# A change to a kernel

A Trainium2 kernel in raw Bass. Each change is traced through the code before it is run; then its result is given, and at the end why.

## The inputs

The reference program's inputs, by name, type and shape:

~~~text
x: float32 [6250, 256]
src: int32 [100000]
dst: int32 [100000]
edge_attr_4: float32 [100000, 4]
edge_attr_8: float32 [100000, 8]
node_vec1: float32 [6250, 1]
L0_gnn_W_gc: float32 [256, 256]
L0_gnn_b_gc: float32 [256]
L0_gnn_W_res: float32 [256, 256]
L0_gnn_b_res: float32 [256]
L0_gnn_Wg: float32 [256, 64]
L0_gnn_bg: float32 [64]
L0_gnn_w1: float32 [64, 256, 512]
L0_gnn_b1: float32 [64, 512]
L0_gnn_w2: float32 [64, 512, 256]
L0_gnn_b2: float32 [64, 256]
L0_gnn_gamma: float32 [256]
L0_gnn_beta: float32 [256]
L1_gnn_w_neigh: float32 [256, 256]
L1_gnn_w_self: float32 [256, 256]
L1_gnn_b_self: float32 [256]
L2_gnn_W_conv: float32 [256, 128]
L2_gnn_b_conv: float32 [128]
L2_gnn_W_lin: float32 [128, 256]
L2_gnn_b_lin: float32 [256]
L3_gnn_sc_w0: float32 [64, 64]
L3_gnn_sc_w1: float32 [64, 64]
L3_gnn_lin1_w0: float32 [64, 64]
L3_gnn_lin1_w1: float32 [64, 64]
L3_gnn_fc_w1: float32 [8, 64]
L3_gnn_fc_w2: float32 [64, 256]
L3_gnn_lin2_w00: float32 [64, 64]
L3_gnn_lin2_w01: float32 [64, 64]
L3_gnn_lin2_w10: float32 [64, 64]
L3_gnn_lin2_w11: float32 [64, 64]
~~~

## The kernel

This version passes the check below. Parts that the changes do not touch are left out, as marked.

~~~python
from contextlib import ExitStack
import numpy as np
import concourse.bass as bass
from concourse import mybir
F32 = mybir.dt.float32
I32 = mybir.dt.int32
U32 = mybir.dt.uint32
BF16 = mybir.dt.bfloat16
ALU = mybir.AluOpType
ACT = mybir.ActivationFunctionType
AX_X = mybir.AxisListType.X
ds = bass.ds
N = 6250
E = 100000
D = 256
P = 125
T = N // P
Q = 128
# ... lines 19 to 24 stand in the diff
CAP = 1024
MT = -(-((2 * N + X_EXP * (Q - 1)) // Q) // 6) * 6
TOK_ROWS = MT * Q
# ... lines 28 to 34 stand in the diff
    def __call__(self, ins):
        self.n += 1
        ins.then_inc(self.sem, 1)
        self.eng.wait_ge(self.sem, self.base + self.n)
def for_tiles(eng, count, body, ahead=(), ring=2):
    def step(t, b, first, last_b):
        for lead, f in ahead:
            if last_b is None or last_b + lead < ring:
                f(t + lead, (b + lead) % ring, first and b + lead < ring)
        body(t, b, first)
# ... lines 45 to 51 left out
    if count > 2 * ring:
        with eng.Fori(1, count // ring - 1) as i:
            for b in range(ring):
                step(ring * i + b, b, False, None)
    for b in range(ring):
# ... lines 57 to 62 stand in the diff
    def __init__(self, nc, ctx, a):
        self.nc, self.a = nc, a
        def sb(name, shape, dt=F32):
            return ctx.enter_context(nc.sbuf_tensor(name, shape, dt))
        self.x = sb("x_res", [P, T, D])
        self.acc_full = sb("acc", [Q, T * 2 * D])
        self.acc = self.acc_full[0:P, :]
        self.src_w = sb("src_w", [Q, 2 * WINDOWS], I32)
        self.dst_w = sb("dst_w", [Q, 2 * WINDOWS])
# ... lines 72 to 78 stand in the diff
        self.deg_in = sb("deg_in", [P, T])
        self.ra = sb("ra", [P, T])
        self.rb = sb("rb", [P, T])
        self.rc = sb("rc", [P, T])
        self.stats = sb("stats", [P, T, 6])
        self.mv = sb("mv", [P, T, 2])
        self.rstd = sb("rstd", [P, T])
        self.nmr = sb("nmr", [P, T])
        self.eps = sb("eps", [Q, 1])
        self.bank = [ctx.enter_context(nc.psum_tensor(f"bank{i}", [Q, 512], F32)) for i in range(8)]
# ... lines 89 to 91 left out
    def phase(self, name):
        return Phase(self, name)
class Phase:
    def __init__(self, net, name):
        self.net, self.nc, self.name = net, net.nc, name
# ... lines 97 to 105 left out
    def sb(self, name, shape, dt=F32):
        return self.ctx.enter_context(self.nc.sbuf_tensor(f"{self.name}_{name}", shape, dt))
    def sem(self, name):
        sem = self.nc.alloc_semaphore(f"{self.name}_{name}")
        self.net.used.append(sem)
        return sem
    def block(self):
        return self.nc.Block()
# ... lines 114 to 120 left out
def split_node(step, dve, ids, tile, lane, whole):
# ... lines 122 to 124 left out
    step(dve.scalar_tensor_tensor(lane, tile, -float(P), lane, ALU.mult, ALU.add))
    low = whole.bitcast(F32)
    step(dve.tensor_scalar(low, lane, 0.0, None, ALU.is_lt))
    step(dve.tensor_tensor(tile, tile, low, ALU.subtract))
    step(dve.scalar_tensor_tensor(lane, low, float(P), lane, ALU.mult, ALU.add))
    step(dve.tensor_scalar(low, lane, float(P), None, ALU.is_ge))
    step(dve.tensor_tensor(tile, tile, low, ALU.add))
    step(dve.scalar_tensor_tensor(lane, low, -float(P), lane, ALU.mult, ALU.add))
def prepare(net):
    nc, a = net.nc, net.a
    COLS = 8
# ... lines 136 to 162 stand in the diff
                pool.memset(net.ones[:, :], 1.0).then_inc(s_const, 1)
# ... lines 164 to 212 stand in the diff
                                         ALU.mult, ALU.add).then_inc(s_pairs, 1)
# ... lines 214 to 258 stand in the diff
        s_own, s_own2 = ph.sem("own"), ph.sem("own2")
        with ph.block() as block:
            @block.vector
            def _(dve):
                with dve.Fori(0, T) as t:
# ... lines 264 to 269 left out
                dve.wait_ge(s_root, 1)
# ... lines 271 to 275 left out
            def _(act):
                act.wait_ge(s_var, T)
                act.activation(net.rstd[:, :], net.mv[:, :, 1], ACT.Sqrt, bias=net.eps[0:P, :]).then_inc(s_root, 1)
                factors(None, None, act, s_own, s_own2)
def node_row(view, t):
    return view[:, ds(t, 1), :].rearrange("p a d -> p (a d)")
def write_table(net, tag, table, scale, bias):
    with net.phase(tag) as ph:
        row = [ph.sb(f"row{b}", [P, D]) for b in (0, 1)]
        s_row, s_out = ph.sem("row"), [ph.sem("out0"), ph.sem("out1")]
        with ph.block() as block:
            @block.scalar
            def _(act):
                def body(t, b, first):
                    if not first:
                        act.wait_ge(s_out[b], (t - b) * 8)
                    act.activation(row[b][:, :], node_row(net.x, t), ACT.Relu, bias=bias[:, ds(t, 1)],
                                   scale=scale[:, ds(t, 1)]).then_inc(s_row, 1)
                for_tiles(act, T, body)
            @block.sync
            def _(sp):
                def body(t, b, first):
                    sp.wait_ge(s_row, t + 1)
                    sp.dma_start(table[ds(P * t, P), :], row[b][:, :]).then_inc(s_out[b], 16)
                for_tiles(sp, T, body)
                for b in (0, 1):
# ... lines 302 to 307 stand in the diff
    LEAD = 2
    with net.phase(tag) as ph:
        msg = [ph.sb(f"msg{r}", [Q, width]) for r in range(SLOTS)]
        hot = [ph.sb(f"hot{r}", [Q, P]) for r in range(SLOTS)]
        idx = [ph.sb(f"idx{g}", [Q, 4], I32) for g in range(GROUPS)]
        s_idx, s_idle = ph.sem("idx"), ph.sem("idle")
        s_msg = [ph.sem(f"msg{r}") for r in range(SLOTS)]
        s_hot, s_sum, s_add, s_clear = ph.sem("hot"), ph.sem("sum"), ph.sem("add"), ph.sem("clear")
        if clear is not None:
            zero, s_zero, s_filled = ph.sb("zero", [Q, 6 * D]), ph.sem("zero"), ph.sem("filled")
        with ph.block() as block:
            @block.gpsimd
            def _(pool):
                with pool.Fori(0, STEPS) as i:
                    for g in range(GROUPS):
                        pool.wait_ge(s_idx, GROUPS * i + g + 1)
                        carry_wait(pool, s_idle)
                        for r in range(4 * g, 4 * g + 4):
                            pool.indirect_dma_start(
                                out=msg[r][:, :], out_offset=None, in_=table[:, :],
                                in_offset=bass.IndirectOffsetOnAxis(ap=idx[g][:, r % 4:r % 4 + 1], axis=0),
                            ).then_inc(s_msg[r], 16)
            @block.vector
            def _(dve):
                def stage(i, g):
                    dve.wait_ge(s_sum, WPI * i + 2 * g + 2)
                    dve.tensor_copy(idx[g][:, :].bitcast(F32),
                                    net.src_w[:, ds(2 * WPI * i + 4 * g, 4)].bitcast(F32)).then_inc(s_idx, 1)
                    for r in range(4 * g, 4 * g + 4):
                        dve.tensor_scalar(hot[r][:, :], net.iota_i[:, 0:P],
                                          net.dst_w[:, ds(2 * WPI * i + r, 1)], None,
                                          ALU.is_equal).then_inc(s_hot, 1)
                def add(i, w):
                    tile = dve.value_load(net.win_tab[0:1, ds(WPI * i + w, 1)], min_val=0, max_val=T - 1)
# ... lines 342 to 347 stand in the diff
                        add(i, 2 * g)
                        add(i, 2 * g + 1)
                        if g + LEAD < GROUPS:
                            stage(i, g + LEAD)
                        elif not last:
                            stage(i + 1, g + LEAD - GROUPS)
                dve.memset(net.acc[:, 0:T * width], 0.0).then_inc(s_clear, 1)
# ... lines 355 to 358 left out
                with dve.Fori(0, STEPS - 1) as i:
# ... lines 360 to 362 left out
            def _(pe):
                pe.sem_inc(s_sum, WPI)
                with pe.Fori(0, STEPS) as i:
                    for w in range(WPI):
                        for r in (2 * w, 2 * w + 1):
# ... lines 368 to 374 stand in the diff
                def _(act):
                    act.activation(zero[:, :], net.iota_i[:, 0:1].broadcast_to([Q, 6 * D]), ACT.Copy,
                                   scale=0.0).then_inc(s_zero, 1)
                @block.sync
                def _(sp):
                    sp.wait_ge(s_zero, 1)
                    with sp.Fori(0, MT // 6) as g:
                        sp.dma_start(clear[ds(6 * Q * g, 6 * Q), :].rearrange("(p r) d -> p (r d)", p=Q),
                                     zero[:, :]).then_inc(s_filled, 16)
                    sp.wait_ge(s_filled, 16 * (MT // 6))
def node_stage(net, tag, chunks, load, stage, products, finish, steps=0, store=None):
    with net.phase(tag) as ph:
        rows = [ph.sb(f"rows{b}", [P, chunks * Q]) for b in (0, 1)]
        cols = [ph.sb(f"cols{b}", [Q, chunks, P]) for b in (0, 1)]
        turned, product = net.bank[0:2], net.bank[2:4]
        s_w, s_staged, s_turned, s_copied = ph.sem("w"), ph.sem("staged"), ph.sem("turned"), ph.sem("copied")
        s_product, s_finished, s_step = ph.sem("product"), ph.sem("finished"), ph.sem("step")
# ... lines 392 to 394 left out
        with ph.block() as block:
            @block.sync
            def _(sp):
                load(sp, ph, s_w)
                if store:
                    def body(t, b, first):
                        sp.wait_ge(s_finished, t + 1)
                        store(sp, t, b).then_inc(s_stored[b], 16)
                    for_tiles(sp, T, body)
                    for b in (0, 1):
                        sp.wait_ge(s_stored[b], 16 * (T // 2))
            @block.scalar
            def _(act):
                def body(t, b, first):
                    if not first:
                        act.wait_ge(s_turned, t - 1)
                    stage(act, t, rows[b]).then_inc(s_staged, 1)
                for_tiles(act, T, body)
            @block.tensor
            def _(pe):
                def turn(t, b, first):
                    pe.wait_ge(s_staged, t + 1)
                    for c in range(chunks):
                        mm = pe.transpose(turned[b][:, c * P:(c + 1) * P], rows[b][:, c * Q:(c + 1) * Q],
# ... lines 419 to 449 left out
        for name, _, pairs in items:
# ... lines 451 to 460 left out
def experts(net, buf, outb, exp_row):
    nc, a = net.nc, net.a
    xm = net.acc_view(D)
    with ExitStack() as ctx:
        def sb(name, shape, dt=F32):
            return ctx.enter_context(nc.sbuf_tensor(f"moe_{name}", shape, dt))
# ... lines 467 to 502 left out
            past, tiles_bc, start = ph.sb("past", [X_EXP, MT]), ph.sb("tiles_bc", [X_EXP, P]), ph.sb("start", [P, X_EXP])
# ... lines 504 to 507 left out
                                                       ph.sem("end"), ph.sem("past"))
            s_rows, s_diff, s_exp, s_zero = ph.sem("rows"), ph.sem("diff"), ph.sem("exp"), ph.sem("zero")
# ... lines 510 to 530 left out
                def _(act):
                    act.wait_ge(s_diff, 1)
                    act.activation(gate[:, :, 1], diff[:, :], ACT.Exp).then_inc(s_exp, 1)
# ... lines 534 to 585 left out
                def _(act):
                    def body(t, b, first):
                        if not first:
                            act.wait_ge(s_sent[b], (t - b) * 16)
                        act.activation(row[b][:, :], node_row(xm, t), ACT.Copy).then_inc(s_row, 1)
                    for_tiles(act, T, body)
                @block.vector
                def _(dve):
                    def body(t, b, first):
                        if not first:
                            dve.wait_ge(s_sent[b], (t - b) * 16)
                        dve.tensor_copy(to[b][:, :].bitcast(F32), node_row(put, t).bitcast(F32)).then_inc(s_to, 1)
                    for_tiles(dve, T, body)
# ... lines 599 to 612 left out
        with net.phase("ffn") as ph:
            R = RING = 6
            KD, KH = D // Q, HID // Q
# ... lines 616 to 628 left out
            s_turned, s_copied, s_hidden, s_gelu = ph.sem("turned"), ph.sem("copied"), ph.sem("hidden"), ph.sem("gelu")
# ... lines 630 to 644 left out
                def _(pool):
                    def body(t, b, first):
                        e = pool.value_load(exp_tab[0:1, ds(t, 1)], min_val=0, max_val=X_EXP - 1)
                        r = b % R
                        if not (first and b < R):
                            pool.wait_ge(s_res, t - R + 1)
                        pool.dma_start(rows[r][:, :], buf[ds(Q * t, Q), :]).then_inc(s_in[r], 16)
                        pool.dma_start(b1[r][:, :], a["L0_gnn_b1"][ds(e, 1)].rearrange("e (p c) -> p (e c)", c=KH)).then_inc(s_in[r], 16)
                        pool.dma_start(b2[r][:, :], a["L0_gnn_b2"][ds(e, 1)].broadcast_to([Q, D])).then_inc(s_in[r], 16)
                    for_tiles(pool, MT, body, ring=RING)
# ... lines 655 to 716 left out
        with net.phase("take") as ph:
            R = 2
# ... lines 719 to 721 left out
            s_of, s_got, s_y, s_step = ph.sem("of"), [ph.sem("got0"), ph.sem("got1")], ph.sem("y"), ph.sem("step")
            with ph.block() as block:
                @block.gpsimd
                def _(pool):
                    def body(t, b, first):
                        pool.wait_ge(s_of, t + 1)
                        carry_wait(pool, s_idle)
                        for k in (0, 1):
                            pool.indirect_dma_start(
                                out=got[b][k][:, :], out_offset=None, in_=outb[:, :],
                                in_offset=bass.IndirectOffsetOnAxis(ap=of[b][:, k:k + 1], axis=0),
                            ).then_inc(s_got[b], 16)
                    for_tiles(pool, T, body)
# ... lines 735 to 756 left out
        s_w, s_part, s_all, s_step, s_yc, s_sq = (ph.sem("w"), ph.sem("part"), ph.sem("all"), ph.sem("step"),
                                                  ph.sem("yc"), ph.sem("sq"))
        s_var, s_root = ph.sem("var"), ph.sem("root")
# ... lines 760 to 762 left out
            def _(sp):
                sp.dma_start(gamma[:, :], row_of(a["L0_gnn_gamma"])).then_inc(s_w, 16)
                sp.dma_start(beta[:, :], row_of(a["L0_gnn_beta"])).then_inc(s_w, 16)
            @block.tensor
            def _(pe):
                for k in (0, 1):
                    pe.wait_ge(s_part, k + 1)
                    pe.matmul(net.bank[k][0:P, 0:D], net.ones[0:P, 0:P], part[:, :], start=True, stop=True).then_inc(s_all, 1)
            @block.scalar
            def _(act):
                act.wait_ge(s_yc, 1)
                act.activation(sq, y, ACT.Square).then_inc(s_sq, 1)
                act.wait_ge(s_var, 1)
                act.activation(scale[:, :], scale[:, :], ACT.Sqrt).then_inc(s_root, 1)
# ... lines 777 to 795 left out
def tensor_product_edges(net, table):
    nc, a = net.nc, net.a
    acc = net.acc_view(2 * D)
    R = 8
    HALVES = 2 * WINDOWS
    with net.phase("tp") as ph:
        attr = [ph.sb(f"attr{w}", [Q, 2, 4]) for w in range(R // 2)]
        scal = [ph.sb(f"scal{w}", [8, WIN]) for w in range(R // 2)]
        fc1, fc2 = ph.sb("fc1", [8, MUL]), ph.sb("fc2", [MUL, 4, MUL])
        hid = [ph.sb(f"hid{w}", [MUL, WIN]) for w in (0, 1)]
        src = [ph.sb(f"src{r}", [Q, D]) for r in range(R)]
        idx = [ph.sb(f"idx{w}", [Q, 2], I32) for w in range(R // 2)]
        hot = [ph.sb(f"hot{r}", [Q, P]) for r in range(R)]
        hots = [ph.sb(f"hots{r}", [Q, 4, P]) for r in (0, 1)]
        msg = [ph.sb(f"msg{r}", [Q, BL, MUL]) for r in (0, 1)]
        s_fc, s_fcs, s_attr = ph.sem("fc"), ph.sem("fcs"), [ph.sem(f"attr{w}") for w in range(R // 2)]
        s_idx, s_src, s_idle = ph.sem("idx"), [ph.sem(f"src{r}") for r in range(R)], ph.sem("idle")
        s_z, s_hid, s_w = ph.sem("z"), ph.sem("hid"), ph.sem("w")
        s_hot, s_hots, s_msg, s_half, s_add = ph.sem("hot"), ph.sem("hots"), ph.sem("msg"), ph.sem("half"), ph.sem("add")
        s_zero = ph.sem("zero")
# ... lines 816 to 821 left out
        with ph.block() as block:
            @block.sync
            def _(sp):
                sp.dma_start(fc1[:, :], a["L3_gnn_fc_w1"][:, :]).then_inc(s_fc, 16)
                for k, of in enumerate(fc2_of):
                    sp.dma_start(fc2[:, k, :], a["L3_gnn_fc_w2"][:, of * MUL:(of + 1) * MUL]).then_inc(s_fc, 16)
                def body(h, b, first):
                    if b % 2:
                        return
                    w = b // 2
                    e0 = sp.value_load(net.win_tab[0:1, ds(WINDOWS + window(h, b), 1)], min_val=0, max_val=E)
# ... lines 833 to 840 stand in the diff
                def body(h, b, first):
                    if b % 2 == 0:
                        pool.wait_ge(s_idx, h + 2)
                        carry_wait(pool, s_idle)
                    pool.indirect_dma_start(
                        out=src[b][:, :], out_offset=None, in_=table[:, :],
                        in_offset=bass.IndirectOffsetOnAxis(ap=idx[b // 2][:, b % 2:b % 2 + 1], axis=0)).then_inc(s_src[b], 16)
                for_tiles(pool, HALVES, body, ring=R)
            @block.scalar
            def _(act):
                def hidden(h, b, first):
# ... lines 852 to 857 left out
                    act.activation(hid[w][:, :], zb[w][0:MUL, 0:WIN], ACT.Silu, scale=8 ** -0.5).then_inc(s_hid, 2)
                def body(h, b, first):
                    act.wait_ge(s_hot, h + 1)
                    act.wait_ge(s_attr[b // 2], 4 * (h - b) + 32)
# ... lines 862 to 869 left out
            def _(pe):
                def first_product(h, b, first):
# ... lines 872 to 874 left out
                    pe.wait_ge(s_attr[w], 4 * (h - b) + 32)
# ... lines 876 to 885 left out
                def body(h, b, first):
# ... lines 887 to 895 left out
                    for c in range(3):
                        mm = pe.matmul(out[:, 4 + c:8:3 - c, :], hots[j][:, 1 + c, :], m[:, 4:6 + c:1 + c, :],
# ... lines 898 to 903 left out
            def _(dve):
                dve.memset(net.acc[:, :], 0.0).then_inc(s_zero, 1)
                dve.wait_ge(s_fc, 16 * 5)
                dve.tensor_scalar(fc2[:, 0:3, :], fc2[:, 0:3, :], 1.679 * MUL ** -0.5, None, ALU.mult).then_inc(s_fcs, 1)
                dve.tensor_scalar(fc2[:, 3, :], fc2[:, 3, :], 1.679 * MUL ** -0.5 * 3 ** -0.5, None, ALU.mult).then_inc(s_fcs, 1)
                def stage(h, b, first):
                    if b % 2 == 0:
                        if not fresh(first, b, R):
                            dve.wait_ge(s_half, h - R + 2)
                        dve.tensor_copy(idx[b // 2][:, :].bitcast(F32),
                                        net.src_w[:, ds(h, 2)].bitcast(F32)).then_inc(s_idx, 2)
                    dve.tensor_scalar(hot[b][:, :], net.iota_i[:, 0:P], net.dst_w[:, ds(h, 1)], None,
                                      ALU.is_equal).then_inc(s_hot, 1)
# ... lines 917 to 923 left out
                def body(h, b, first):
# ... lines 925 to 931 left out
                    sv = src[b][:, :].rearrange("p (b n) -> p b n", n=MUL)
                    dve.tensor_tensor(m[:, 0:8:4, :], wv[:, 0:2, :], sv[:, 0:1, :].broadcast_to([Q, 2, MUL]), ALU.mult)
                    quad = m.rearrange("p (g k) n -> p g k n", g=2)[:, :, 1:4, :]
                    dve.tensor_tensor(quad, bc(wv[:, 2:4, :], 2, [Q, 2, 3, MUL]),
                                      bc(sv[:, 1:4, :], 1, [Q, 2, 3, MUL]), ALU.mult).then_inc(s_msg, 1)
                    if j == 0 and not fresh(first, b, 2):
                        add(h - 2, window(h, b) - 1, (b // 2 + 1) % 2, fresh(first, b, 4))
# ... lines 939 to 946 stand in the diff
        table0, table1 = dram(nc, "table0", [N, D]), dram(nc, "table1", [N, D])
# ... lines 948 to 953 stand in the diff
                                  scale=net.rstd[:, ds(t, 1)])
        def four_products(pe, cols, po):
            for c in range(4):
                mm = pe.matmul(po[0:P, 0:D], cols[:, c, :], net.got["w"][:, c, :], start=(c == 0), stop=(c == 3))
# ... lines 958 to 976 stand in the diff
        def finish0(dve, step, t, b, po):
            row = node_row(acc256, t)
            step(dve.tensor_tensor(row, po[0:P, 0:D], net.got["b1"][:, :], ALU.add))
            return dve.tensor_tensor(row, row, net.got["b2"][:, :], ALU.add)
# ... lines 981 to 1002 left out
        def factors2(step, dve, act, s1, s2):
            if act:
                act.wait_ge(s2, 1)
                act.activation(net.ra[:, :], net.ra[:, :], ACT.Sqrt).then_inc(s1, 1)
            else:
                dve.tensor_scalar(net.ra[:, :], net.deg_in[:, :], 1.0, None, ALU.add).then_inc(s2, 1)
                dve.wait_ge(s1, 1)
                step(dve.reciprocal(net.ra[:, :], net.ra[:, :]))
        layer_stats(net, "ln2", factors2)
        with ExitStack() as c2:
# ... lines 1013 to 1015 left out
            def products2(pe, cols, po):
                for c in (0, 1):
                    mm = pe.matmul(po[0:P, 0:half], cols[:, c, :], net.got["w"][:, c, :], start=(c == 0), stop=(c == 1))
# ... lines 1019 to 1048 left out
        with ExitStack() as c3:
# ... lines 1050 to 1056 left out
            def products3(pe, cols, po):
                w = net.got["w"]
                for c in (0, 1):
                    pe.matmul(po[0:P, c * Q:(c + 1) * Q], cols[:, c, :], w[:, c, :], start=(c == 0), stop=True,
                              skip_group_check=True)
                    mm = pe.matmul(po[0:P, D + c * Q:D + (c + 1) * Q], cols[:, c, :], w[:, 2 + c, :], start=False,
# ... lines 1063 to 1077 left out
        with ExitStack() as c4:
            row4 = [c4.enter_context(nc.sbuf_tensor(f"row4_{b}", [P, D], F32)) for b in (0, 1)]
            def stage4(act, t, rows):
                of = node_row(acc512, t).rearrange("p (b u) -> p b u", u=MUL)
                to = rows[:, :].rearrange("p (b u) -> p b u", u=MUL)
# ... lines 1083 to 1086 left out
            def products4(pe, cols, po):
                w = net.got["w"]
                for c in range(4):
                    mm = pe.matmul(po[0:P, c * MUL:(c + 1) * MUL], cols[:, c, :], w[:, min(c, 1), :], start=(c == 0),
                                   stop=True, skip_group_check=True)
                return mm
            def finish4(dve, step, t, b, po):
                xr = node_row(net.x, t)
                sc = net.rc[:, ds(t, 1)]
                dve.scalar_tensor_tensor(row4[b][:, 0:MUL], po[0:P, 0:MUL], sc, xr[:, 0:MUL], ALU.mult, ALU.add)
                return dve.scalar_tensor_tensor(row4[b][:, MUL:D].rearrange(parts, c=3),
                                                po[0:P, MUL:D].rearrange("p (c u) -> p c u", c=3), sc,
                                                xr[:, MUL:D].rearrange(parts, c=3), ALU.mult, ALU.add)
            def store4(sp, t, b):
                return sp.dma_start(out[ds(P * t, P), :], row4[b][:, :])
            node_stage(net, "node4", 4, loader(("w", [Q, 2, MUL], lambda w: [
# ... lines 1103 to 1108 stand in the diff
        s_w, s_step = ph.sem("w"), ph.sem("step")
        with ph.block() as block:
            @block.sync
            def _(sp):
                sp.dma_start(b_conv[:, :], row_of(net.a["L2_gnn_b_conv"])).then_inc(s_w, 16)
            @block.vector
            def _(dve):
                step = Chain(dve, s_step)
                wide = [P, T, half]
                step(dve.tensor_tensor(acc, acc, own, ALU.add))
                step(dve.tensor_tensor(acc, acc, bc(net.ra[:, :], 2, wide), ALU.mult))
                dve.wait_ge(s_w, 16)
                step(dve.tensor_tensor(acc, acc, bc(b_conv[:, :], 1, wide), ALU.add))
def load_node_attr(net):
    with net.phase("attr") as ph:
        s_w, s_t = ph.sem("w"), ph.sem("t")
        rows = ph.sb("rows", [T, P])
        with ph.block() as block:
            @block.sync
            def _(sp):
                sp.dma_start(rows[:, :], net.a["node_vec1"].rearrange("(t p) k -> t (p k)", p=P)).then_inc(s_w, 16)
            @block.tensor
            def _(pe):
                pe.wait_ge(s_w, 16)
                pe.transpose(net.bank[0][0:P, 0:T], rows[:, :], net.ident[0:T, 0:T]).then_inc(s_t, 1)
            @block.vector
            def _(dve):
                dve.wait_ge(s_t, 1)
                dve.tensor_copy(net.rc[:, :], net.bank[0][0:P, 0:T])
_OUT_SHAPE = (N, D)
def kernel(**inputs):
    import concourse.bacc as _bacc
    from concourse.bass_utils import run_bass_kernel_spmd as _run
    src, dst = np.asarray(inputs["src"]), np.asarray(inputs["dst"])
    arrays = {}
    edge_index = np.full((E + WIN, 2), -1, np.int32)
# ... lines 1145 to 1169 left out
~~~

## The check

Each version is built for the chip and then run in the instruction-level simulator with its race detector on. The run must end, and the outputs must be finite and agree with the reference within bounds. A version can fail by a data race, a semaphore race, a deadlock, NaN or inf, wrong values, a read of memory that it has not written, or a refusal by the build. The simulator fills memory that was never written with NaN and refuses most reads of bytes that still belong to an earlier tile. The race detector takes semaphore waits and drains, with what follows from them, as order. Queue order serves between TensorE's matmuls and transposes, except in the row-tile case below; on another engine it does not order a compute instruction's write after an earlier compute instruction's read, whatever the distance. It also counts as data races, when nothing orders them, two engines on one PSUM bank and 32-partition quadrant, reads included; two matmuls from different row tiles of one tiling mode into one bank and quadrant; and two Pool instructions in which different Q7 cores both read or both write the same 16 partitions, the cores being counted from each operand's start partition. A wait on an engine's compute instruction covers its earlier compute instructions. Most reads of SBUF or PSUM bytes last written under another tensor's name are refused, padding included.

## Change 1, to the kernel above

~~~diff
--- before.py
+++ after.py
@@ -19,6 +19,8 @@
 WIN = 2 * Q
 WPI = 8
 WINDOWS = -(-((E + T * (WIN - 1)) // WIN) // WPI) * WPI
+GROUPS_W = 4
+WG = WINDOWS // GROUPS_W
 EC = E // P
 X_EXP = 64
 HID = 512
@@ -28,7 +30,7 @@
 MUL = 64
 LN_EPS = 1e-5
 BN_EPS = 1e-5
-assert N == P * T and E == P * EC and T % 2 == 0
+assert N == P * T and E == P * EC and T % 2 == 0 and WINDOWS == WG * GROUPS_W and WG <= Q
 class Chain:
     def __init__(self, eng, sem, base=0):
         self.eng, self.sem, self.base, self.n = eng, sem, base, 0
@@ -57,6 +59,8 @@
         step(count - ring + b, b, False, b)
 def carry_wait(eng, sem):
     eng.sem_inc(sem, 1)
+def dram(nc, name, shape, dt=F32):
+    return nc.dram_tensor(name, shape, dt, kind="Internal").ap()
 def bc(ap, axis, shape):
     return ap.unsqueeze(axis).broadcast_to(shape)
 class Net:
@@ -72,7 +76,13 @@
         self.win_tab = sb("win_tab", [1, 2 * WINDOWS], I32)
         self.ident = sb("ident", [Q, Q])
         self.iota_i = sb("iota_i", [Q, WINDOWS])
-        self.part_i = sb("part_i", [Q, 2])
+        self.first_edge = sb("first_edge", [WG, GROUPS_W], I32)
+        self.base_col = sb("base_col", [WG, GROUPS_W])
+        self.below = sb("below", [P, T])
+        self.flag = sb("flag", [1, 1], I32)
+        self.edges = dram(nc, "edges", [E + WIN, 2], I32)
+        self.attr = dram(nc, "attr", [E + WIN, 4])
+        self.scal_t = dram(nc, "scal_t", [8, E + WIN])
         self.ones = sb("ones", [Q, Q])
         self.tri = sb("tri", [Q, Q])
         self.deg_out = sb("deg_out", [P, T])
@@ -136,27 +146,29 @@
     with net.phase("prep") as ph:
         base = net.acc
         ids = [base[:, k * EC:(k + 1) * EC].bitcast(I32) for k in (0, 1)]
-        tiles = [base[:, (2 + k) * EC:(3 + k) * EC] for k in (0, 1)]
-        lanes = [base[:, (4 + k) * EC:(5 + k) * EC] for k in (0, 1)]
-        whole = [base[:, (6 + k) * EC:(7 + k) * EC].bitcast(I32) for k in (0, 1)]
+        next_dst = base[:, 2 * EC:3 * EC].bitcast(I32)
+        tiles, lanes = base[:, 3 * EC:4 * EC], base[:, 4 * EC:5 * EC]
+        whole = base[:, 5 * EC:6 * EC].bitcast(I32)
+        dst_f, next_f = base[:, 6 * EC:7 * EC], base[:, 7 * EC:8 * EC]
+        junk = base[:, 8 * EC:9 * EC]
+        tiles_bf, lanes_bf = ph.sb("tiles_bf", [P, EC], BF16), ph.sb("lanes_bf", [P, EC], BF16)
+        iota_bf = ph.sb("iota_bf", [P, P], BF16)
         lane_hot = [ph.sb(f"lane_hot{k}", [P, COLS, P], BF16) for k in (0, 1)]
         tile_hot = [ph.sb(f"tile_hot{k}", [P, COLS, T], BF16) for k in (0, 1)]
         zero_bf = ph.sb("zero_bf", [P, P], BF16)
+        bounds = ph.sb("bounds", [P, T])
+        below, count = net.below, ph.sb("count", [P, T])
+        bad = ph.sb("bad", [P, 1])
         col = ph.sb("col", [T, 8])
         coli = ph.sb("coli", [T, 1], I32)
         past = ph.sb("past", [T, WINDOWS])
-        base_row = ph.sb("base_row", [Q, WINDOWS])
-        erow = ph.sb("erow", [1, WINDOWS])
-        edges_w = ph.sb("edges_w", [Q, 4 * WINDOWS], I32)
+        first_col = ph.sb("first_col", [WG, GROUPS_W])
+        number = ph.sb("number", [WG, GROUPS_W])
         s_const, s_x, s_ids = ph.sem("const"), ph.sem("x"), [ph.sem("src"), ph.sem("dst")]
         s_step, s_hot, s_used, s_hist = ph.sem("step"), ph.sem("hot"), ph.sem("used"), ph.sem("hist")
-        s_deg, s_cnt, s_pairs, s_end = ph.sem("deg"), ph.sem("cnt"), ph.sem("pairs"), ph.sem("end")
-        s_past, s_sum, s_tab, s_win = ph.sem("past"), ph.sem("sum"), ph.sem("tab"), ph.sem("win")
-        s_win2, s_zero = ph.sem("win2"), ph.sem("zero")
-        hist = net.bank[0:2]
-        tile_h, first_h, base_h = net.bank[2], net.bank[3], net.bank[4]
-        small = net.bank[5]
-        edge_rows = a["edge_index"]
+        s_below, s_cnt, s_pairs, s_end = ph.sem("below"), ph.sem("cnt"), ph.sem("pairs"), ph.sem("end")
+        s_past, s_sum, s_copies, s_zero = ph.sem("past"), ph.sem("sum"), ph.sem("copies"), ph.sem("zero")
+        hist, tile_h, first_h, small, by_window = net.bank[0], net.bank[2], net.bank[3], net.bank[5], net.bank[4]
         with ph.block() as block:
             @block.gpsimd
             def _(pool):
@@ -164,49 +176,52 @@
                 pool.memset(net.eps[:, :], LN_EPS).then_inc(s_const, 1)
                 pool.iota(net.iota_i[:, :], [[1, WINDOWS]], base=0, channel_multiplier=0,
                           allow_small_or_imprecise_dtypes=True).then_inc(s_const, 1)
-                pool.iota(net.part_i[:, :], [[0, 2]], base=0, channel_multiplier=1,
+                pool.iota(number[:, :], [[WIN * WG, GROUPS_W]], base=0, channel_multiplier=WIN,
                           allow_small_or_imprecise_dtypes=True).then_inc(s_const, 1)
                 pool.wait_ge(s_const, 4)
                 pool.affine_select(out=net.ident[:, :], in_=net.ones[:, :], compare_op=ALU.is_equal, fill=0.0,
                                    base=0, pattern=[[-1, Q]], channel_multiplier=1).then_inc(s_const, 1)
                 pool.affine_select(out=net.tri[:, :], in_=net.ones[:, :], compare_op=ALU.is_ge, fill=0.0,
                                    base=-1, pattern=[[1, Q]], channel_multiplier=-1).then_inc(s_const, 1)
-            def load_windows(eng, first, count, sem):
-                eng.wait_ge(s_tab, 2)
-                with eng.Fori(first, first + count) as w:
-                    e0 = eng.value_load(net.win_tab[0:1, ds(WINDOWS + w, 1)], min_val=0, max_val=E)
-                    eng.dma_start(edges_w[:, ds(4 * w, 4)],
-                                  edge_rows[ds(e0, WIN), :].rearrange("(p j) w -> p (j w)", j=2)).then_inc(sem, 16)
             @block.sync
             def _(sp):
-                for k, name in enumerate(("src", "dst")):
-                    sp.dma_start(ids[k], a[name].rearrange("(p c) -> p c", c=EC)).then_inc(s_ids[k], 16)
-                xv = a["x"].rearrange("(t p) d -> p t d", p=P)
-                sp.dma_start(net.x[:, :, :], xv).then_inc(s_x, 16)
-                load_windows(sp, 0, WINDOWS // 2, s_win)
+                dst, tail = a["dst"], (P - 1) * EC
+                sp.dma_start(ids[1], dst.rearrange("(p c) -> p c", c=EC)).then_inc(s_ids[1], 16)
+                sp.dma_start(next_dst[0:P - 1, :],
+                             dst[1:tail + 1].rearrange("(p c) -> p c", c=EC)).then_inc(s_ids[1], 16)
+                sp.dma_start(next_dst[P - 1:P, 0:EC - 1], dst[tail + 1:E].unsqueeze(0)).then_inc(s_ids[1], 16)
+                sp.dma_start(next_dst[P - 1:P, EC - 1:EC], dst[E - 1:E].unsqueeze(0)).then_inc(s_ids[1], 16)
+                sp.dma_start(ids[0], a["src"].rearrange("(p c) -> p c", c=EC)).then_inc(s_ids[0], 16)
+                sp.dma_start(net.x[:, :, :], a["x"].rearrange("(t p) d -> p t d", p=P)).then_inc(s_x, 16)
                 sp.wait_ge(s_x, 16)
             @block.scalar
             def _(act):
-                load_windows(act, WINDOWS // 2, WINDOWS // 2, s_win2)
+                for to, of, rows in ((net.edges, a["edge_index"], 208), (net.attr, a["edge_attr"], 416)):
+                    act.dma_start(to.rearrange("(r n) k -> r (n k)", r=rows),
+                                  of.rearrange("(r n) k -> r (n k)", r=rows)).then_inc(s_copies, 16)
+                act.dma_start(net.scal_t.rearrange("k (r n) -> (k r) n", r=32),
+                              a["edge_scal_t"].rearrange("k (r n) -> (k r) n", r=32)).then_inc(s_copies, 16)
+                act.wait_ge(s_copies, 48)
             @block.vector
             def _(dve):
                 step = Chain(dve, s_step)
                 dve.memset(zero_bf[:, :], 0.0).then_inc(s_zero, 1)
                 dve.wait_ge(s_const, 6)
-                for k in (0, 1):
-                    dve.wait_ge(s_ids[k], 16)
-                    split_node(step, dve, ids[k], tiles[k], lanes[k], whole[k])
-                with dve.Fori(0, EC // COLS) as g:
-                    for k in (0, 1):
-                        dve.wait_ge(s_used, 2 * g + 1 + k)
-                        dve.tensor_tensor(lane_hot[k][:, :, :], bc(lanes[k][:, ds(COLS * g, COLS)], 2, [P, COLS, P]),
-                                          bc(net.iota_i[0:P, 0:P], 1, [P, COLS, P]), ALU.is_equal).then_inc(s_hot, 1)
-                        dve.tensor_tensor(tile_hot[k][:, :, :], bc(tiles[k][:, ds(COLS * g, COLS)], 2, [P, COLS, T]),
-                                          bc(net.iota_i[0:P, 0:T], 1, [P, COLS, T]), ALU.is_equal).then_inc(s_hot, 1)
-                dve.wait_ge(s_hist, 2)
-                dve.tensor_scalar(net.deg_out[:, :], hist[0][0:P, 0:T], 1.0, None, ALU.max)
-                dve.tensor_copy(net.deg_in[:, :], hist[1][0:P, 0:T]).then_inc(s_deg, 1)
-                dve.wait_ge(s_cnt, 1)
+                dve.tensor_copy(iota_bf[:, :], net.iota_i[0:P, 0:P])
+                step(dve.tensor_scalar(bounds[:, :], net.iota_i[0:P, 0:T], float(P), float(P), ALU.mult, ALU.add))
+                dve.wait_ge(s_ids[1], 64)
+                dve.tensor_copy(next_f, next_dst)
+                step(dve.tensor_copy(dst_f, ids[1]))
+                for b in range(T):
+                    dve.tensor_scalar(junk, dst_f, bounds[:, b:b + 1], 0.0, ALU.is_lt, ALU.add,
+                                      accum_out=below[:, b:b + 1]).then_inc(s_below, 1)
+                dve.wait_ge(s_below, T)
+                dve.tensor_copy(count[:, 0:1], below[:, 0:1])
+                dve.tensor_tensor(count[:, 1:T], below[:, 1:T], below[:, 0:T - 1], ALU.subtract)
+                step(dve.tensor_tensor(junk, dst_f, next_f, ALU.is_gt))
+                dve.tensor_reduce(bad[:, :], junk, AX_X, ALU.add).then_inc(s_below, 1)
+                dve.wait_ge(s_cnt, 2)
+                dve.tensor_copy(net.flag[:, :], small[0:1, 2:3])
                 step(dve.tensor_copy(col[:, 0:1], small[0:T, 0:1]))
                 ceil_div(step, dve, col[:, 1:2], col[:, 0:1], WIN, coli[:, :], col[:, 2:3])
                 dve.scalar_tensor_tensor(col[:, 3:4], col[:, 1:2], -float(WIN), col[:, 0:1],
@@ -214,45 +229,91 @@
                 dve.wait_ge(s_end, 1)
                 step(dve.tensor_tensor(col[:, 4:5], small[0:T, 1:2], col[:, 1:2], ALU.add))
                 dve.tensor_scalar(past[:, :], net.iota_i[0:T, :], col[:, 4:5], None, ALU.is_ge).then_inc(s_past, 1)
-                dve.wait_ge(s_sum, 3)
-                dve.tensor_scalar(net.win_tab[0:1, 0:WINDOWS], tile_h[0:1, 0:WINDOWS], float(T - 1), None,
-                                  ALU.min).then_inc(s_tab, 1)
-                step(dve.scalar_tensor_tensor(erow[:, :], net.iota_i[0:1, :], float(WIN), first_h[0:1, 0:WINDOWS],
-                                              ALU.mult, ALU.add))
-                dve.tensor_scalar(net.win_tab[0:1, WINDOWS:2 * WINDOWS], erow[:, :], float(E), None,
-                                  ALU.min).then_inc(s_tab, 1)
-                step(dve.tensor_scalar(base_row[:, :], base_h[:, 0:WINDOWS], float(T - 1), float(P),
-                                       ALU.min, ALU.mult))
-                dve.wait_ge(s_win, 16 * (WINDOWS // 2))
-                dve.wait_ge(s_win2, 16 * (WINDOWS // 2))
-                got = edges_w[:, :].rearrange("p (w j k) -> p w j k", j=2, k=2)
-                dve.tensor_copy(net.src_w[:, :].rearrange("p (w j) -> p w j", j=2), got[:, :, :, 0])
-                dve.tensor_tensor(net.dst_w[:, :].rearrange("p (w j) -> p w j", j=2), got[:, :, :, 1],
-                                  bc(base_row[:, :], 2, [Q, WINDOWS, 2]), ALU.subtract)
+                dve.wait_ge(s_sum, 2 + 2 * GROUPS_W)
+                dve.tensor_scalar(net.win_tab[0:1, 0:WINDOWS], tile_h[0:1, 0:WINDOWS], float(T - 1), None, ALU.min)
+                step(dve.scalar_tensor_tensor(junk[0:1, 0:WINDOWS], net.iota_i[0:1, :], float(WIN),
+                                              first_h[0:1, 0:WINDOWS], ALU.mult, ALU.add))
+                dve.tensor_scalar(net.win_tab[0:1, WINDOWS:2 * WINDOWS], junk[0:1, 0:WINDOWS], float(E), None, ALU.min)
+                step(dve.tensor_tensor(first_col[:, :], number[:, :], by_window[0:WG, 0:GROUPS_W], ALU.add))
+                dve.tensor_scalar(net.first_edge[:, :], first_col[:, :], float(E), None, ALU.min)
+                dve.tensor_scalar(net.base_col[:, :], by_window[0:WG, GROUPS_W:2 * GROUPS_W], float(T - 1), float(P),
+                                  ALU.min, ALU.mult)
+                dve.wait_ge(s_ids[0], 16)
+                split_node(step, dve, ids[0], tiles, lanes, whole)
+                dve.tensor_copy(tiles_bf[:, :], tiles)
+                step(dve.tensor_copy(lanes_bf[:, :], lanes))
+                with dve.Fori(0, EC // COLS // 2) as g:
+                    for k in (0, 1):
+                        dve.wait_ge(s_used, 2 * g + 1 + k)
+                        cols = ds(COLS * (2 * g + k), COLS)
+                        dve.tensor_tensor(lane_hot[k][:, :, :], bc(lanes_bf[:, cols], 2, [P, COLS, P]),
+                                          bc(iota_bf[:, :], 1, [P, COLS, P]), ALU.is_equal).then_inc(s_hot, 1)
+                        dve.tensor_tensor(tile_hot[k][:, :, :], bc(tiles_bf[:, cols], 2, [P, COLS, T]),
+                                          bc(iota_bf[:, 0:T], 1, [P, COLS, T]), ALU.is_equal).then_inc(s_hot, 1)
+                dve.wait_ge(s_hist, 1)
+                dve.tensor_scalar(net.deg_out[:, :], hist[0:P, 0:T], 1.0, None, ALU.max)
+                dve.memset(net.deg_in[:, :], 0.0)
             @block.tensor
             def _(pe):
-                pe.wait_ge(s_zero, 1)
-                for k in (0, 1):
-                    pe.matmul(hist[k][0:P, 0:T], zero_bf[:, :], zero_bf[:, 0:T], start=True, stop=False,
-                              skip_group_check=True).then_inc(s_used, 1)
-                with pe.Fori(0, EC // COLS) as g:
-                    for k in (0, 1):
-                        pe.wait_ge(s_hot, 4 * g + 2 + 2 * k)
-                        for j in range(COLS):
-                            mm = pe.matmul(hist[k][0:P, 0:T], lane_hot[k][:, j, :], tile_hot[k][:, j, :],
-                                           start=False, stop=False, skip_group_check=True)
-                        mm.then_inc(s_used, 1)
-                for k in (0, 1):
-                    pe.matmul(hist[k][0:P, 0:T], zero_bf[:, :], zero_bf[:, 0:T], start=False, stop=True,
-                              skip_group_check=True).then_inc(s_hist, 1)
-                pe.wait_ge(s_deg, 1)
-                pe.matmul(small[0:T, 0:1], net.deg_in[:, :], net.ones[0:P, 0:1], start=True, stop=True).then_inc(s_cnt, 1)
+                pe.wait_ge(s_const, 6)
+                pe.wait_ge(s_below, T + 1)
+                pe.matmul(small[0:T, 0:1], count[:, :], net.ones[0:P, 0:1], start=True, stop=True).then_inc(s_cnt, 1)
+                pe.matmul(small[0:1, 2:3], bad[:, :], net.ones[0:P, 0:1], start=True, stop=True).then_inc(s_cnt, 1)
                 pe.wait_ge(s_pairs, 1)
                 pe.matmul(small[0:T, 1:2], net.tri[0:T, 0:T], col[:, 1:2], start=True, stop=True).then_inc(s_end, 1)
                 pe.wait_ge(s_past, 1)
                 pe.matmul(tile_h[0:1, 0:WINDOWS], net.ones[0:T, 0:1], past[:, :], start=True, stop=True).then_inc(s_sum, 1)
                 pe.matmul(first_h[0:1, 0:WINDOWS], col[:, 3:4], past[:, :], start=True, stop=True).then_inc(s_sum, 1)
-                pe.matmul(base_h[:, 0:WINDOWS], net.ones[0:T, :], past[:, :], start=True, stop=True).then_inc(s_sum, 1)
+                for g in range(GROUPS_W):
+                    of = past[:, WG * g:WG * (g + 1)]
+                    pe.matmul(by_window[0:WG, g:g + 1], of, col[:, 3:4], start=True, stop=True).then_inc(s_sum, 1)
+                    pe.matmul(by_window[0:WG, GROUPS_W + g:GROUPS_W + g + 1], of, net.ones[0:T, 0:1],
+                              start=True, stop=True).then_inc(s_sum, 1)
+                pe.wait_ge(s_zero, 1)
+                pe.matmul(hist[0:P, 0:T], zero_bf[:, :], zero_bf[:, 0:T], start=True, stop=False,
+                          skip_group_check=True).then_inc(s_used, 2)
+                with pe.Fori(0, EC // COLS // 2) as g:
+                    for k in (0, 1):
+                        pe.wait_ge(s_hot, 4 * g + 2 + 2 * k)
+                        for j in range(COLS):
+                            mm = pe.matmul(hist[0:P, 0:T], lane_hot[k][:, j, :], tile_hot[k][:, j, :],
+                                           start=False, stop=False, skip_group_check=True)
+                        mm.then_inc(s_used, 1)
+                pe.matmul(hist[0:P, 0:T], zero_bf[:, :], zero_bf[:, 0:T], start=False, stop=True,
+                          skip_group_check=True).then_inc(s_hist, 1)
+def load_windows(net):
+    with net.phase("windows") as ph:
+        got = [ph.sb(f"got{g}", [WG, 2 * WIN], I32) for g in range(GROUPS_W)]
+        src = [ph.sb(f"src{g}", [WG, WIN]) for g in range(GROUPS_W)]
+        dst = [ph.sb(f"dst{g}", [WG, WIN]) for g in range(GROUPS_W)]
+        s_got, s_flat, s_turned = ph.sem("got"), ph.sem("flat"), ph.sem("turned")
+        of_src, of_dst = net.bank[0:2], net.bank[2:4]
+        with ph.block() as block:
+            @block.gpsimd
+            def _(pool):
+                for g in range(GROUPS_W):
+                    pool.indirect_dma_start(
+                        out=got[g][:, :], out_offset=None, in_=net.edges[:, :],
+                        in_offset=bass.IndirectOffsetOnAxis(ap=net.first_edge[:, g:g + 1], axis=0)).then_inc(s_got, 16)
+            @block.vector
+            def _(dve):
+                dve.wait_ge(s_got, 16 * GROUPS_W)
+                for g in range(GROUPS_W):
+                    dve.tensor_copy(src[g][:, :], got[g][:, 0::2]).then_inc(s_flat, 1)
+                    dve.tensor_scalar(dst[g][:, :], got[g][:, 1::2], net.base_col[:, g:g + 1], None,
+                                      ALU.subtract).then_inc(s_flat, 1)
+                dve.wait_ge(s_turned, 4 * GROUPS_W)
+                for j in (0, 1):
+                    dve.tensor_copy(net.src_w[:, j::2], of_src[j][:, 0:WINDOWS])
+                    dve.tensor_copy(net.dst_w[:, j::2], of_dst[j][:, 0:WINDOWS])
+            @block.tensor
+            def _(pe):
+                for g in range(GROUPS_W):
+                    pe.wait_ge(s_flat, 2 * g + 2)
+                    for j in (0, 1):
+                        for of, to in ((src[g], of_src[j]), (dst[g], of_dst[j])):
+                            pe.transpose(to[:, WG * g:WG * (g + 1)], of[:, j::2],
+                                         net.ident[0:WG, 0:WG]).then_inc(s_turned, 1)
 def layer_stats(net, tag, factors):
     with net.phase(tag) as ph:
         s_stat, s_step, s_var, s_root = ph.sem("stat"), ph.sem("step"), ph.sem("var"), ph.sem("root")
@@ -302,6 +363,7 @@
                     sp.wait_ge(s_out[b], 16 * (T // 2))
 def aggregate(net, tag, table, width, clear=None):
     acc = net.acc_view(width)
+    degrees = clear is not None
     SLOTS = 2 * WPI
     GROUPS = WPI // 2
     STEPS = WINDOWS // WPI
@@ -342,6 +404,9 @@
                     dve.wait_ge(s_sum, WPI * i + w + 1 + WPI)
                     dve.wait_ge(s_add, WPI * i + w + 1)
                     row = node_row(acc, tile)
+                    if degrees:
+                        degree = net.deg_in[:, ds(tile, 1)]
+                        dve.tensor_tensor(degree, degree, net.bank[w][0:P, width:width + 1], ALU.add)
                     dve.tensor_tensor(row, row, net.bank[w][0:P, 0:width], ALU.add).then_inc(s_add, 1)
                 def steps(i, last):
                     for g in range(GROUPS):
@@ -368,7 +433,11 @@
                             pe.wait_ge(s_hot, SLOTS * i + r + 1)
                             pe.wait_ge(s_msg[r], 16 * i + 16)
                             mm = pe.matmul(net.bank[w][0:P, 0:width], hot[r][:, :], msg[r][:, :],
-                                           start=(r % 2 == 0), stop=(r % 2 == 1))
+                                           start=(r % 2 == 0), stop=(r % 2 == 1 and not degrees),
+                                           skip_group_check=degrees)
+                            if degrees:
+                                mm = pe.matmul(net.bank[w][0:P, width:width + 1], hot[r][:, :], net.ones[:, 0:1],
+                                               start=False, stop=(r % 2 == 1), skip_group_check=True)
                         mm.then_inc(s_sum, 1)
             if clear is not None:
                 @block.scalar
@@ -833,8 +902,8 @@
                     if not fresh(first, b, R):
                         sp.wait_ge(s_half, h - R + 2)
                     sp.dma_start(attr[w][:, :, :].rearrange("p j k -> p (j k)"),
-                                 a["edge_attr"][ds(e0, WIN), :].rearrange("(p j) k -> p (j k)", j=2)).then_inc(s_attr[w], 16)
-                    sp.dma_start(scal[w][:, :], a["edge_scal_t"][:, ds(e0, WIN)]).then_inc(s_attr[w], 16)
+                                 net.attr[ds(e0, WIN), :].rearrange("(p j) k -> p (j k)", j=2)).then_inc(s_attr[w], 16)
+                    sp.dma_start(scal[w][:, :], net.scal_t[:, ds(e0, WIN)]).then_inc(s_attr[w], 16)
                 for_tiles(sp, HALVES, body, ring=R)
             @block.gpsimd
             def _(pool):
@@ -939,8 +1008,6 @@
                 dve.wait_ge(s_zero, 1)
                 for_tiles(dve, HALVES, body, ahead=((4, stage),), ring=R)
                 add(2 * WINDOWS - 2, WINDOWS - 1, (WINDOWS - 1) % 2, False)
-def dram(nc, name, shape, dt=F32):
-    return nc.dram_tensor(name, shape, dt, kind="Internal").ap()
 def gnn_kernel(nc, a, out):
     with ExitStack() as ctx:
         net = Net(nc, ctx, a)
@@ -948,6 +1015,7 @@
         table2, table3 = dram(nc, "table2", [N, D // 2]), dram(nc, "table3", [N, D])
         buf, outb = dram(nc, "token_rows", [TOK_ROWS, D]), dram(nc, "expert_rows", [TOK_ROWS, D])
         prepare(net)
+        load_windows(net)
         acc256, acc128, acc512 = net.acc_view(D), net.acc_view(D // 2), net.acc_view(2 * D)
         def relu_norm(act, t, rows):
             return act.activation(rows, node_row(net.x, t), ACT.Relu, bias=net.nmr[:, ds(t, 1)],
@@ -958,19 +1026,16 @@
             return mm
         def factors0(step, dve, act, s1, s2):
             if act:
-                act.activation(net.ra[:, :], net.deg_out[:, :], ACT.Sqrt).then_inc(s1, 1)
-                act.wait_ge(s2, 1)
-                act.activation(net.rb[:, :], net.rb[:, :], ACT.Sqrt).then_inc(s1, 1)
+                act.activation(net.rb[:, :], net.deg_out[:, :], ACT.Sqrt).then_inc(s1, 1)
             else:
-                dve.tensor_scalar(net.rb[:, :], net.deg_in[:, :], 1.0, None, ALU.max).then_inc(s2, 1)
-                dve.wait_ge(s1, 2)
-                step(dve.reciprocal(net.ra[:, :], net.ra[:, :]))
+                dve.wait_ge(s1, 1)
                 step(dve.reciprocal(net.rb[:, :], net.rb[:, :]))
-                step(dve.tensor_tensor(net.rc[:, :], net.ra[:, :], net.nmr[:, :], ALU.mult))
-                step(dve.tensor_tensor(net.ra[:, :], net.ra[:, :], net.rstd[:, :], ALU.mult))
+                step(dve.tensor_tensor(net.rc[:, :], net.rb[:, :], net.nmr[:, :], ALU.mult))
+                step(dve.tensor_tensor(net.ra[:, :], net.rb[:, :], net.rstd[:, :], ALU.mult))
         layer_stats(net, "ln0", factors0)
         write_table(net, "tab0", table0, net.ra, net.rc)
         aggregate(net, "agg0", table0, D, clear=buf)
+        root_of_degree(net)
         def stage0(act, t, rows):
             act.activation(rows[:, 0:D], node_row(acc256, t), ACT.Copy, scale=net.rb[:, ds(t, 1)])
             return relu_norm(act, t, rows[:, D:2 * D])
@@ -1103,6 +1168,19 @@
                 (w[MUL * h:MUL * (h + 1), k, :], a["L3_gnn_lin2_w" + n][:, :])
                 for k, h, n in ((0, 0, "00"), (0, 1, "01"), (1, 0, "10"), (1, 1, "11"))])),
                 stage4, products4, finish4, steps=0, store=store4)
+def root_of_degree(net):
+    with net.phase("root") as ph:
+        s_clip, s_root, s_step = ph.sem("clip"), ph.sem("root"), ph.sem("step")
+        with ph.block() as block:
+            @block.vector
+            def _(dve):
+                dve.tensor_scalar(net.rb[:, :], net.deg_in[:, :], 1.0, None, ALU.max).then_inc(s_clip, 1)
+                dve.wait_ge(s_root, 1)
+                dve.reciprocal(net.rb[:, :], net.rb[:, :]).then_inc(s_step, 1)
+            @block.scalar
+            def _(act):
+                act.wait_ge(s_clip, 1)
+                act.activation(net.rb[:, :], net.rb[:, :], ACT.Sqrt).then_inc(s_root, 1)
 def scale_and_bias(net, acc, own, b_conv):
     half = D // 2
     with net.phase("gcn") as ph:
~~~

### Trace

1. The hunks, in order.
- Constants: `GROUPS_W`, `WG` and an assert.
- `dram` moves up. `Net` drops `part_i` and gains `first_edge`, `base_col`, `below`, `flag`, and DRAM `edges`, `attr`, `scal_t`.
- `prepare`: counts by comparison in `below`, one histogram in bank 0, `by_window` in bank 4, DRAM copies on `s_copies`.
- `load_windows`: indirect gathers on `s_got`, transposes into banks 0 to 3.
- `aggregate`: a degree column in each bank and an add into `deg_in`.
- `tensor_product_edges`: reads `net.attr` and `net.scal_t`.
- `factors0` and `root_of_degree`: `rb` is used twice.

2. Shapes. (100000 + 50*255) // 256 is 440, already a multiple of 8, so `WG` = 110 <= 128 and the assert holds. `EC` = 800; nine slices end at column 7200 of 25600. `bounds` is (b+1)*125. The copies divide: 100256/208 = 482, 100256/416 = 241, 100256/32 = 3133. ACT waits 48 for three DMAs of 16, so the DRAM copies are complete before the block ends.

3. Is `next_dst` fully written? Rows 0..123 take dst[1:99201], 99200 = 124*800 values. Row 124 takes dst[99201:100000], 799 values, and one more at column 799. Four DMAs give 64, which is what `dve.wait_ge(s_ids[1], 64)` asks. It is complete before `tensor_copy(next_f, next_dst)`.

4. Constants. Pool increments `s_const` at ones, eps, iota and number (4), then ident and tri (6). DVE and PE both wait for 6, so `number`, `tri` and `ones` are ready. The iota step 256*110 = 28160 and the largest value 112384 are exact in fp32.

5. The `below` loop. `dve.tensor_scalar(junk, dst_f, bounds[:, b:b + 1], 0.0, ALU.is_lt, ALU.add, accum_out=below[:, b:b + 1])` runs 50 times. Bounds and `dst_f` are behind `step`. Each trip writes its own column of `below`, but all write `junk` with no wait between. Does that count as a race? Nothing reads `junk` within the loop, so no trip writes over bytes that an earlier trip reads; the hazard is write after write on one in-order queue. The check's wording names a write after a read as unordered, and the Trainium skill makes VectorE's queue strict FIFO with a drain between ops, warning only of read after write. This stays the open risk. After `dve.wait_ge(s_below, T)` the next writer of `junk` is ordered, and its reader, the reduce, comes after `step`.

6. `count`, `bad` and PE. `s_below` becomes 51 at the reduce; PE waits `T + 1`, which covers the count writes too. Two matmuls give `s_cnt` 2. DVE reads bank 5 at columns 0 and 2; PE's next write into bank 5 waits for `s_pairs`, which comes on a DVE instruction after those reads. No bank conflict there. The later write of `junk[0:1, 0:WINDOWS]` follows the reduce through `s_cnt`.

7. Window starts. `s_sum` receives 2 + 4*2 = 10, the awaited value. `by_window` columns 0..3 hold past-weighted `col3`, columns 4..7 the tile number. Each `start=True` clears only bits, and the finished columns keep their data, as the Trainium skill states under PSUM. `first_col` is stepped before it is clipped to E in `first_edge`.

8. Histogram. 800/8/2 = 50 trips. The opening matmul adds 2 to `s_used`: trip 0 waits 1 and 2, trip 1 waits 3 and 4, trip 49 waits 99 and 100. PE adds one per k, so each wait of trip 1 is met by the release of that same buffer. `s_hot` waits are 2 and 4 for trip 0, and 198 and 200 for trip 49, matching two increments per k. Values up to 124 are exact in bf16. DVE reads bank 0 only after `s_hist`.

9. `load_windows`. Each gather takes 110 indices and writes 512 int32 per partition, while a row of `net.edges` has 2. Does it fetch 256 consecutive rows? The offset scales by the row, and the destination has 512 elements; the highest start E plus 256 rows equals the tensor's end. How the builder sizes the run is not printed, and the Trainium skill does not say. `first_edge` was written in the previous phase, and the wait is 64 for four DMAs.

10. Transposes. `of[:, j::2]` is [110, 128], output [128, 110] at columns 110g, ending at 440. There are 16 increments and DVE waits for 16, so banks 0..3 are read only when PE is finished. Entry (p, w) is edge 2p+j of window w, the old layout in `src_w[:, j::2]`. Floats of ids below 6250 convert to I32 exactly; padding -1 minus a base never matches a lane.

11. Degree column. For r even the row matmul has `start=True`, clearing bank w's bits; the degree matmul with `start=False` overwrites column 256. For r odd both accumulate. `mm` is the degree matmul, so `s_sum` comes after both. Column 256 lies inside 512. The main columns end with no `stop`, which the Trainium skill says has no effect on hardware; `skip_group_check` is set.

12. Does PE rewrite bank w while DVE reads it? For i=1, w=0, PE waits `s_hot` 17, issued by `stage(1, 0)`, which follows `add(0, 4)` and `add(0, 5)` on DVE. The wait covers the earlier degree and row reads of bank 0. For w=7, the hots come from `stage(1, 3)`, after `add(1, 3)`, hence after `add(0, 7)`. Closed.

13. Could two degree adds hit one tile unsafely? The following `add` waits for `s_add`, whose increment is on the row add after the degree add, thus covering it. `deg_in` is zeroed in `prepare`, and its printed readers, `root_of_degree` and `factors2`, come after `agg0`.

14. `factors0`: ACT writes `rb` from `deg_out`, DVE waits 1 and steps each operation. `write_table` uses `ra` and `rc`, not `rb`. `root_of_degree` orders clip, Sqrt, reciprocal by `s_clip` and `s_root`; `stage0` reads `rb` a phase later.

15. Space. `prep` loses 7040+1760+1760 bytes and gains about 4 KiB; `load_windows` takes 16 KiB per partition beside roughly 167 KiB of residents. Whether a left-out line still uses `part_i` cannot be told.

16. Weighing. No certain fault was found. The repeated `junk` writes could be called a data race, and the wide gather could misread. The riskiest new access is the DVE degree read of bank w, closed by `pe.wait_ge(s_hot, SLOTS * i + r + 1)`. The forecast is a pass, with a data race on `junk` as the alternative.

Verdict before the run: it passes the check (chance of passing: 62 in 100).

### Result

The version failed with a data race.

~~~text
RaceCondition: Single-core race (core 0)
WRITE(acc) without proper synchronization with prior op WRITE(acc) which is DVE instruction #6, but this WRITE is only synchronized with DVE instructions through #5.
Prior Instruction I-85 : DVE TensorScalarPtr wait:S[prep_step]>=2 out=[dt.float32@acc_set+6400:[[25600, 125], [1, 800]], dt.float32@below_set:[[50, 125], [1, 1]]] in=[dt.float32@acc_set+4800:[[25600, 125], [1, 800]], dt.float32@prep_bounds_set:[[50, 125], [1, 1]], 0] op0=AluOpType.is_lt reverse0=False op1=AluOpType.add reverse1=False apply_transpose=False is_tensor_scalar_addr=False is_scalar_tensor_tensor=False is_tensor_tensor_scan=False negate_second_output=False  update:S[prep_below]++1
Current Instruction I-86 : DVE TensorScalarPtr out=[dt.float32@acc_set+6400:[[25600, 125], [1, 800]], dt.float32@below_set+1:[[50, 125], [1, 1]]] in=[dt.float32@acc_set+4800:[[25600, 125], [1, 800]], dt.float32@prep_bounds_set+1:[[50, 125], [1, 1]], 0] op0=AluOpType.is_lt reverse0=False op1=AluOpType.add reverse1=False apply_transpose=False is_tensor_scalar_addr=False is_scalar_tensor_tensor=False is_tensor_tensor_scan=False negate_second_output=False  update:S[prep_below]++1
  F
~~~

## Trying a fix

Step 5 named this risk. I-85 (#6, columns 0) and I-86 are trips 0 and 1; both write 800 values of `junk` at `acc_set+6400`. The step wait reaches only #5, the `dst_f` copy. Each trip must wait for the earlier trips' `s_below` increments; no other printed loop repeats this.

~~~diff
--- before.py
+++ after.py
@@ -214,4 +214,6 @@
                 step(dve.tensor_copy(dst_f, ids[1]))
                 for b in range(T):
+                    if b:
+                        dve.wait_ge(s_below, b)
                     dve.tensor_scalar(junk, dst_f, bounds[:, b:b + 1], 0.0, ALU.is_lt, ALU.add,
                                       accum_out=below[:, b:b + 1]).then_inc(s_below, 1)
~~~

Trip b now waits until all b earlier comparisons have finished, so every pair of `junk` writes is ordered. The counts stay at T after the loop and T + 1 after the reduce, and every later increment is ordered after these waits, so neither deadlock nor semaphore race should follow. No space is added. The remaining risk is a second fault hidden so far, above all the wide gather in `load_windows` or the degree column; a pass is likelier. Chance of passing: 84 in 100.

The patched version passed the check.

The pass confirms that ordering the trips' `junk` writes on `s_below` was all this check required; the patched version was not run on a chip. The patch removes the reported race with one slice kept. The counts in `below` and the rest of the change are kept. No other printed place needs mending.

## Why change 1 failed

The rule is the check's: its race detector takes semaphore waits and drains, with what follows from them, as order. The message shows that VectorE's queue order did not serve between these two successive writes of the same bytes, so they needed a wait or a drain even though nobody reads them. Before the change there was no such slice: the degrees came from histograms whose one-hot tiles were rewritten only behind `s_used`.

No result depends on which trash write lands last, because `junk` is rewritten before the reduce reads it and each count has its own column. Only the checker objects, so the patch supplies an order that the check requires and that no result depends on; a chip was not run.

The trace in hindsight. Step 5 reached the exact lines and asked the right question, then left it as an open risk: "the hazard is write after write on one in-order queue. The check's wording names a write after a read as unordered". It leaned on the rule's silence on write after write as if that gave order, although the check says that the detector "takes semaphore waits and drains, with what follows from them, as order". The drain between ops that the step took from the Trainium skill is there a start-to-start gap, not a visibility fence.

Step 16 forecast a pass while naming `junk` only as the alternative. It called the degree read of bank w the riskiest new access; that read was ordered, and the unordered `junk` writes were the greater risk. The wide gather doubted in step 9 stands unchanged in the patched version, which passed.

To carry over. When successive VectorE instructions write the same bytes, as in a loop with `accum_out` that dumps its elementwise output into one throwaway tile, check that a semaphore wait or a drain orders each write after the last: this race detector can report such a write after write as a race even when nobody reads the bytes.
